# A change to a kernel

A Trainium2 kernel in raw Bass. Each change is traced through the code before it is run; then its result is given, and at the end why.

## The inputs

From the reference program:

~~~python
kernel_name = 'mk_decoder_preln_d1_seqx_r8_2d7449'
~~~

The reference program's inputs, by name, type and shape:

~~~text
x: float32 [2, 256, 512]
ctx_4096: float32 [2, 512, 512]
L0_attn_norm_w: float32 [512]
L0_attn_in_proj_w: float32 [18560, 512]
L0_attn_conv_w: float32 [10240, 4]
L0_attn_conv_b: float32 [10240]
L0_attn_dt_bias: float32 [128]
L0_attn_A_log: float32 [128]
L0_attn_Dp: float32 [128]
L0_attn_gnorm_w: float32 [8192]
L0_attn_out_proj_w: float32 [512, 8192]
L0_xattn_x1_scale: float32 [1]
L0_xattn_x1_zp: float32 [1]
L0_xattn_x2_scale: float32 [1]
L0_xattn_x2_zp: float32 [1]
L0_ffn_W_up: float32 [512, 512]
L0_ffn_gate_w: float32 [4, 512]
L0_ffn_expert_bias: float32 [4]
L0_ffn_lora_A: float32 [4, 8, 512]
L0_ffn_lora_B: float32 [4, 512, 8]
~~~

## The kernel

This version passes the check below. Parts that the changes do not touch are left out, as marked.

~~~python
from contextlib import ExitStack
import numpy as np
import concourse.bass as bass
from concourse import mybir
P = 128
D_MODEL = 512
KT = D_MODEL // P
TOK = 512
BLK = TOK // P
SEQS, SEQ = 2, 256
GROUPS = 8
PAIRS = 8
HEADS = 16
HD = 64
TILES = 2 * PAIRS + 2
CONVS = PAIRS + 2
WRING = 3
LEAD = 2
RING = 4
HALF = PAIRS // 2
TAPS = 4
PAD_TILES = 4
ROW = 32
EPS = 1e-5
MASKED = -1e30
EXPERTS, RANK = 4, 8
LORA = EXPERTS * RANK
ROUND = float(2 ** 23)
MID = 128.0
# ... lines 30 to 32 left out
ACT = mybir.ActivationFunctionType
ALU = mybir.AluOpType
AX_X = mybir.AxisListType.X
CREDIT = 2
O_CREDIT = 2 * BLK
A_CREDIT = BLK
def decoder_program(nc, x, w_in, conv_tab, d_tab, gn_tab, nw_tab, dtb_tab, alog_tab, w_out, ctx_in,
# ... lines 40 to 43 left out
    with ExitStack() as stack:
        def sem(name):
            return stack.enter_context(nc.semaphore(name))
# ... lines 47 to 49 left out
        def put(name, shape, dt, at=None):
            size = int(np.prod(shape[1:])) * (2 if dt == BF16 else 4)
            where = top[0] if at is None else at[0]
            t = nc.alloc_sbuf_tensor_at(name, shape, dt, offset=where)
            place[name] = where
            if at is None:
                top[0] = where + (size + 31) // 32 * 32
            else:
                at[0] = where + (size + 31) // 32 * 32
            return t
# ... lines 60 to 184 left out
        ps_p = [stack.enter_context(nc.psum_tensor(f"ps_p{i}", [P, TOK], F32)) for i in range(2)]
        ps_a = stack.enter_context(nc.psum_tensor("ps_a", [P, 2, TOK], F32))
        ps_t = stack.enter_context(nc.psum_tensor("ps_t", [P, TOK], F32))
        ps_y = stack.enter_context(nc.psum_tensor("ps_y", [P, TOK], F32))
        ps_o = stack.enter_context(nc.psum_tensor("ps_o", [P, TOK], F32))
        ps_x = stack.enter_context(nc.psum_tensor("ps_x", [P, TOK], F32))
# ... lines 191 to 283 left out
        def past(eng, s, count):
            if isinstance(count, int) and count < 1:
                return
            eng.wait_ge(s, count)
        def following(g, u, by):
            return (g + (u + by) // PAIRS, (u + by) % PAIRS)
        def exists(last, u, by):
            return not last or u + by < PAIRS
        def run_steps(eng, step):
            for u in range(HALF):
                step(0, u, False, True)
            with eng.Fori(0, GROUPS - 1) as g:
                for u in range(HALF, PAIRS):
                    step(g, u, False, False)
                for u in range(HALF):
                    step(g + 1, u, False, False)
            for u in range(HALF, PAIRS):
                step(GROUPS - 1, u, True, False)
        def hid_tile(u):
            return 2 + 2 * u
        def gate_tile(u):
            return 3 + 2 * u
        def conv_of(t):
            return t if t < 2 else 1 + t // 2
        def free_slot(g, u):
            return O_CREDIT + 2 * BLK * g - (BLK if u < HALF else 0)
        def turn_bank(k):
            return ps_t if k % 2 == 0 else ps_y
        def turn_bank_bf(k):
            return turn_bank(k)[:, 0:TOK // 2].bitcast(BF16)
        def bank_of(p, t):
            if isinstance(p, int) and p == 0 and t in (2, 3):
                return (ps_o, ps_x)[t - 2]
            return ps_p[t % 2]
# ... lines 318 to 321 left out
        def _(sp):
            def load_w(p, t):
                past(sp, w_lo_made, TILES * p + t - WRING + 1)
                sp.dma_start(w_raw[:, t % WRING, :],
                             w_in[bass.ds(TILES * p + t, 1)].rearrange("o p d -> p (o d)")
                             ).then_inc(w_in_s[t % WRING], 16)
            def load_wo(g, u):
                past(sp, wo_lo_made, CREDIT + PAIRS * g + u - 1)
                sp.dma_start(wo_raw[:, u % 2, :],
                             w_out[bass.ds(PAIRS * g + u, 1)].rearrange("o p d -> p (o d)")
                             ).then_inc(wo_in_s[u % 2], 16)
            def load_rows(g, u):
                past(sp, acs_spread, PAIRS * g + u - 1)
                for h in range(2):
                    sp.dma_start(rows[ROW * h:ROW * h + 2, u % 2, :].bitcast(F32),
                                 acs_rows[:, bass.ds(PAIRS * g + u, 1), h].rearrange("s o t -> s (o t)")
                                 ).then_inc(rows_in[u % 2], 16)
# ... lines 339 to 359 left out
            for t in range(2 + 2 * LEAD + WRING, 2 + 2 * LEAD + 5):
                load_w(0, t)
            def step(g, u, last, first):
                if exists(last, u, 2):
                    load_rows(*following(g, u, 2))
                if exists(last, u, LEAD):
                    load_w(*weights_ahead(g, u, 0))
                if exists(last, u, 2):
                    load_wo(*following(g, u, 2))
                if exists(last, u, LEAD):
                    load_w(*weights_ahead(g, u, 1))
                    if u == 5 and not last or u == 6:
                        load_w(*weights_ahead(g, u, 2))
            def weights_ahead(g, u, i):
                p, v = following(g, u, LEAD)
                t = hid_tile(v) + i - (1 if u == 6 else 0)
                return p, t + 5
# ... lines 377 to 391 left out
            sp.wait_ge(stored, 16 * BLK)
        @block.gpsimd
        def _(pool):
            nc.gpsimd.memset(half_f[:], -0.5).then_inc(pool_pre, 1)
            for ap in (ident, ident_bf):
                nc.gpsimd.memset(ap[:], 0.0).then_inc(pool_pre, 1)
            nc.gpsimd.memset(causal[:], 1.0).then_inc(pool_pre, 1)
            nc.gpsimd.memset(ones_f[:], 1.0).then_inc(pool_pre, 1)
            nc.gpsimd.memset(one_row[:], 1.0).then_inc(pool_pre, 1)
            pool.wait_ge(pool_pre, 6)
            for ap in (ident, ident_bf):
                nc.gpsimd.affine_select(out=ap[:], in_=ap[:], compare_op=ALU.not_equal, fill=1.0, base=0,
                                        pattern=[[-1, P]], channel_multiplier=1).then_inc(pool_pre, 1)
            nc.gpsimd.affine_select(out=causal[:], in_=causal[:], compare_op=ALU.is_ge, fill=0.0, base=0,
                                    pattern=[[1, P]], channel_multiplier=-1).then_inc(pool_pre, 1)
            pool.sem_inc(cdec_made, CREDIT)
            pool.sem_inc(y_lo_made, CREDIT)
            pool.wait_ge(vec_pre, V_VAR)
            nc.gpsimd.tensor_tensor(rstd_t[:], var_e[:], half_f[:], ALU.pow).then_inc(pool_pre, 1)
            pool.wait_ge(vec_pre, V_MS)
            nc.gpsimd.tensor_tensor(rms[:], ms_e[:], half_f[:], ALU.pow).then_inc(pool_pre, 1)
            for b in range(BLK):
                if b < 2:
                    pool.wait_ge(act_pre, A_HS + b)
                else:
                    pool.wait_ge(vec_pre, V_HS + b - 2)
                nc.gpsimd.tensor_tensor(acc[:, b, :], acc[:, b, :], xt[:, b, :], ALU.add
                                        ).then_inc(pool_pre, 1)
            def c_decayed(g, u):
                if u == 0:
                    pool.wait_ge(c_copied, g + 1)
                pool.wait_ge(e_made, PAIRS * g + u + 1)
                pool.wait_ge(y_made, CREDIT + PAIRS * g + u - 1)
                for h in range(2):
                    ins = nc.gpsimd.tensor_tensor(c_dec[:, u % 2, h], eacs[:, u % 2, h], c_cur[:], ALU.mult)
                ins.then_inc(cdec_made, 1)
            def low_part(g, u):
                pool.wait_ge(y_hi_made, PAIRS * g + u + 1)
                pool.wait_ge(o_made, free_slot(g, u))
                nc.gpsimd.tensor_tensor(y_lo[:, u, :], yg[:, u % 2, :], y_hi[:, u, :].bitcast(F32),
                                        ALU.subtract).then_inc(y_lo_made, 1)
            def norm(g):
                pool.wait_ge(ss_kept, g + 1)
                pool.wait_ge(o_added, A_CREDIT + 2 * BLK * g)
                nc.gpsimd.tensor_tensor(rstd_g[:], ss_g[:], half_f[:], ALU.pow).then_inc(rstd_made, 1)
            c_decayed(0, 0)
            def step(g, u, last, first):
                if exists(last, u, 1):
                    c_decayed(*following(g, u, 1))
                low_part(g, u)
                if u == 0 and not first:
                    norm(g - 1)
            run_steps(pool, step)
            norm(last_group)
            def inverse_deviation(i):
                b = slice(2 * (i % SEQS), 2 * (i % SEQS) + 2)
                pool.wait_ge(var_set, i + 1)
                nc.gpsimd.tensor_tensor(rstd_t[:, b], var_e[:, b], half_f[:, 0:2],
                                        ALU.pow).then_inc(rstd_set, 1)
            for i in range(SEQS):
                inverse_deviation(i)
            for i, (raw, hi, lo) in enumerate(((wz, wz_hi, wz_lo), (wup, wup_hi, wup_lo))):
                pool.wait_ge(f_hi_made, i + 1)
                nc.gpsimd.tensor_tensor(lo[:], raw[:], hi[:].bitcast(F32), ALU.subtract
                                        ).then_inc(f_lo_made, 1)
            for i in range(SEQS, 2 * SEQS):
                inverse_deviation(i)
        @block.scalar
        def _(act):
            act.sem_inc(ysq_made, CREDIT)
            act.sem_inc(prev_made, CREDIT)
            act.wait_ge(wdt_in, 16)
            nc.scalar.activation(wdt_hi[:], wdt_raw[:], ACT.Copy).then_inc(act_pre, 1)
            def hi_part(p, t):
                act.wait_ge(w_in_s[t % WRING], 96 * p + 16 * (t // WRING + 1))
                past(act, proj_made, TILES * p + t - WRING + 1)
                nc.scalar.activation(w_hi[:, t % WRING, :], w_raw[:, t % WRING, :],
                                     ACT.Copy).then_inc(w_hi_made, 1)
            act.wait_ge(pool_pre, G_CONST + 2)
            for b in range(2):
                act.wait_ge(vec_pre, V_ACC + b)
                nc.scalar.activation(hs[:, b, :], acc[:, b, :], ACT.Copy, scale=rms[:, b:b + 1]
                                     ).then_inc(act_pre, 1)
            hi_part(0, 0)
            act.wait_ge(tabs_in, 16 * 7)
            for k in range(KT):
                act.wait_ge(pe_pre, k + 1)
                nc.scalar.activation(h_hi[:, k, :], h_banks[k][:], ACT.Copy,
                                     scale=nw[:, k:k + 1]).then_inc(act_pre, 1)
            hi_part(0, 1)
            hi_part(0, 2)
            nc.scalar.activation(neg_a[:], alog[:], ACT.Exp).then_inc(act_pre, 1)
            act.wait_ge(pe_pre, PE_DT)
            nc.scalar.activation(dt_abs[:], ps_x[:], ACT.Abs, bias=dtb[:, 0:1]).then_inc(act_pre, 1)
            act.wait_ge(act_pre, A_ABS)
            nc.scalar.activation(ex[:], dt_abs[:], ACT.Exp, scale=-1.0).then_inc(act_pre, 1)
            def tap(p, t):
                i = conv_of(t)
                act.wait_ge(proj_made, TILES * p + t + 1)
                past(act, silu_made, CONVS * p + i - 1)
                nc.scalar.activation(cacc[:, i % 2].rearrange("c b t -> c (b t)"), bank_of(p, t)[:],
                                     ACT.Identity, bias=conv_g[:, i, TAPS:TAPS + 1],
                                     scale=conv_g[:, i, TAPS - 1:TAPS]).then_inc(tapped, 1)
            def tanh_conv(p, t):
                i = conv_of(t)
                act.wait_ge(conved, 3 * (CONVS * p + i) + 3)
                nc.scalar.activation(th[:, i % 2, :], cacc[:, i % 2].rearrange("c b t -> c (b t)"),
                                     ACT.Tanh).then_inc(conv_tanh, 1)
            def tanh_gate(p, u):
                act.wait_ge(proj_made, TILES * p + gate_tile(u) + 1)
                past(act, gate_made, PAIRS * p + u)
                nc.scalar.activation(thg[:], bank_of(p, gate_tile(u))[:], ACT.Tanh, scale=0.5).then_inc(gate_tanh, 1)
            def exp_rows(g, u):
                act.wait_ge(acs_spread, PAIRS * g + u + 1)
                act.wait_ge(cdec_made, CREDIT + PAIRS * g + u - 1)
                nc.scalar.activation(
                    eacs[:, u % 2], ps_a[:].rearrange("n h (b c i) -> n h b c i", b=SEQS, c=2)[:, :, :, 1, :],
                    ACT.Exp).then_inc(e_made, 1)
            def fall(g, u):
                if u == 0:
                    act.wait_ge(head_tabs, g + 1)
                act.wait_ge(acs_spread, PAIRS * g + u + 1)
                act.wait_ge(y_made, CREDIT + PAIRS * g + u - 1)
                for h in range(2):
                    for b in range(BLK):
                        ins = nc.scalar.activation(
                            decay[:, u % 2, h, b * P:(b + 1) * P], ps_a[:, h, b * P:(b + 1) * P], ACT.Relu,
                            scale=-1.0, bias=acs_g[:, b, 2 * u + h:2 * u + h + 1])
                ins.then_inc(fall_made, 1)
            def exp_decay(g, u):
                act.wait_ge(fall_made, PAIRS * g + u + 1)
                nc.scalar.activation(decay[:, u % 2], decay[:, u % 2], ACT.Exp, scale=-1.0
                                     ).then_inc(l_made, 1)
            def keep_state(g, u):
                act.wait_ge(state_made, CREDIT + PAIRS * g + u + 1)
                act.wait_ge(y_made, CREDIT + PAIRS * g + u - 1)
                nc.scalar.copy(prev[:, u % 2], ps_x[:, 0:2 * P].rearrange("n (b c) -> n b c", b=SEQS)
                               ).then_inc(prev_made, 1)
            def high_and_square(g, u):
                act.wait_ge(yg_made, PAIRS * g + u + 1)
                act.wait_ge(o_made, free_slot(g, u))
                nc.scalar.activation(y_hi[:, u, :], yg[:, u % 2, :], ACT.Copy).then_inc(y_hi_made, 1)
                act.wait_ge(ysum_made, CREDIT + PAIRS * g + u - 1)
                nc.scalar.activation(ysq[:, u % 2, :], yg[:, u % 2, :], ACT.Square).then_inc(ysq_made, 1)
            def hi_part_out(g, u):
                if u == 0:
                    act.wait_ge(out_tab_set, g + 1)
                act.wait_ge(wo_in_s[u % 2], 64 * g + 16 * (u // 2 + 1))
                act.wait_ge(o_made, free_slot(g, u))
                nc.scalar.activation(wo_hi[:, u, :], wo_raw[:, u % 2, :], ACT.Copy,
                                     scale=gn_g[:, u:u + 1]).then_inc(wo_hi_made, 1)
            def keep_bc(g):
                act.wait_ge(b_turned, g + 1)
                past(act, state_made, CREDIT + PAIRS * g)
                nc.scalar.copy(b_tok[:], ps_o[:, 0:2 * P].rearrange("n (b c) -> n b c", b=SEQS)
                               ).then_inc(btok_made, 1)
                act.wait_ge(silu_made, CONVS * g + 2)
                act.wait_ge(cdec_made, CREDIT + PAIRS * g)
                nc.scalar.copy(c_cur[:], c_t[:].rearrange("n (b c i) -> n b c i", b=SEQS, c=2)[:, :, 1, :]
                               ).then_inc(c_copied, 1)
            def keep_half(g, b):
                act.wait_ge(o_made, O_CREDIT + 2 * BLK * g + b + 1)
                nc.scalar.copy(o_part[:, b, :], ps_o[:]).then_inc(o_kept, 1)
            def context_scaled(q):
                act.wait_ge(scales_set, 1)
                act.wait_ge(ctx_in[q], 16)
                nc.scalar.activation(ctx_raw[:, q], ctx_raw[:, q], ACT.Relu, scale=inv[:, 1:2],
                                     bias=cst[:, 3:4]).then_inc(ctx_scaled, 1)
            def context_levels(q):
                act.wait_ge(ctx_rounded, q + 1)
                nc.scalar.activation(lvl2[:, q], ctx_raw[:, q], ACT.Identity, bias=unround[:, 0:1]
                                     ).then_inc(lvl2_made, 1)
            act.wait_ge(conv_tab_set, 1)
            for t in (0, 1):
                hi_part(0, t + WRING)
                tap(0, t)
            hi_part(0, 5)
            tanh_gate(0, 0)
            act.wait_ge(vec_pre, V_ACS)
            for b in range(SEQS):
                nc.scalar.activation(dtd_h[:, b, :], acs_h[:, 2 * b * P:(2 * b + 1) * P], ACT.Exp,
                                     scale=-1.0, bias=acs_h[:, (2 * b + 1) * P - 1:(2 * b + 1) * P]
                                     ).then_inc(act_pre, 1)
            act.wait_ge(pe_pre, PE_ACS_T)
            nc.scalar.activation(acs_all[:].rearrange("t b h -> t (b h)"), ps_y[:], ACT.Copy
                                 ).then_inc(act_pre, 1)
            act.wait_ge(pe_pre, PE_DT_T)
            nc.scalar.activation(dt_all[:].rearrange("t b h -> t (b h)"), ps_t[:], ACT.Copy
                                 ).then_inc(act_pre, 1)
            tanh_conv(0, 0)
            tanh_conv(0, 1)
            tap(0, 2)
            exp_rows(0, 0)
            hi_part(0, 6)
            tanh_conv(0, 2)
            fall(0, 0)
            keep_bc(0)
            exp_decay(0, 0)
            tap(0, 4)
            hi_part(0, 7)
            tanh_conv(0, 4)
            keep_state(0, 0)
            tanh_gate(0, 1)
            def step(g, u, last, first):
                near = exists(last, u, 1)
                ahead = exists(last, u, LEAD)
                p, v = following(g, u, LEAD)
                nxt = following(g, u, 1)
                if near:
                    exp_rows(*nxt)
                    fall(*nxt)
                if u == 7 and near:
                    keep_bc(nxt[0])
                if ahead:
                    hi_part(p, hid_tile(v) + 2 if u != 6 else 3)
                if u == 6 and not last:
                    tanh_conv(g + 1, 0)
                if near:
                    exp_decay(*nxt)
                hi_part_out(g, u)
                if last and u == 7:
                    context_scaled(0)
                high_and_square(g, u)
                if u == 6 and ahead:
                    tap(p, 1)
                    hi_part(p, 4)
                if ahead:
                    tap(p, hid_tile(v))
                if u == 6 and ahead:
                    tanh_conv(p, 1)
                    keep_state(*nxt)
                if ahead:
                    hi_part(p, hid_tile(v) + 3)
                    tanh_conv(p, hid_tile(v))
                if u >= HALF:
                    keep_half(g, u - HALF)
                if near and not (u == 6 and ahead):
                    keep_state(*nxt)
                if ahead:
                    tanh_gate(p, v)
                if u == 5 and not last:
                    hi_part(g + 1, 2)
                    act.wait_ge(conv_tab_set, g + 2)
                    tap(g + 1, 0)
            run_steps(act, step)
            context_levels(0)
            context_scaled(1)
            context_levels(1)
            def affine_stream(q):
                act.wait_ge(affine_set, q + 1)
                for b in (2 * q, 2 * q + 1):
                    nc.scalar.activation(n_t[:, b, :], acc[:, b, :], ACT.Identity, scale=aff[:, 0, b:b + 1],
                                         bias=aff[:, 1, b:b + 1]).then_inc(affine_made, 1)
            affine_stream(0)
            act.wait_ge(ffn_in, 80)
            act.wait_ge(o_made, O_CREDIT + 2 * BLK * GROUPS)
            for raw, hi in ((wz, wz_hi), (wup, wup_hi)):
                nc.scalar.activation(hi[:].rearrange("d k o -> d (k o)"), raw[:].rearrange("d k o -> d (k o)"),
                                     ACT.Copy).then_inc(f_hi_made, 1)
            affine_stream(1)
            nc.scalar.activation(lb_s[:], lb[:], ACT.Copy).then_inc(f_hi_made, 1)
            for i in range(2 * SEQS):
                q, j = divmod(i, 2)
                act.wait_ge(lvl1_turned, i + 1)
                nc.scalar.copy(lvl1_t[:, 2 * j:2 * j + 2, 2 * q * P:2 * (q + 1) * P],
                               turn_banks[j][:, 0:TOK // 2].bitcast(BF16).rearrange("d (k t) -> d k t", k=2)
                               ).then_inc(lvl1_kept, 1)
            for q in range(SEQS):
                act.wait_ge(shift_set, q + 1)
                for b in (2 * q, 2 * q + 1):
                    nc.scalar.activation(n_t[:, b, :], acc[:, b, :], ACT.Identity, scale=rstd_t[:, b:b + 1],
                                         bias=mshift[:, b:b + 1]).then_inc(n_made, 1)
                for j in range(2):
                    act.wait_ge(n_turned, 2 * q + j + 1)
                    nc.scalar.activation(n_hi[:, 2 * j:2 * j + 2, 2 * q * P:2 * (q + 1) * P],
                                         turn_banks[2 * q + j][:].rearrange("d (k t) -> d k t", k=2),
                                         ACT.Copy).then_inc(n_hi_made, 1)
            act.wait_ge(z_made, SEQS)
            nc.scalar.copy(z_t[:], ps_t[0:LORA + EXPERTS, :]).then_inc(zt_kept, 1)
        @block.tensor
        def _(pe):
            pe.sem_inc(y_made, CREDIT)
            pe.sem_inc(state_made, CREDIT)
            pe.sem_inc(o_made, O_CREDIT)
            pe.sem_inc(ss_summed, 1)
            def three(bank, stat_hi, stat_lo, mov_hi, mov_lo, first, last):
                nc.tensor.matmul(bank, stat_hi, mov_hi, start=first, stop=False)
                nc.tensor.matmul(bank, stat_lo, mov_hi, start=False, stop=False)
                return nc.tensor.matmul(bank, stat_hi, mov_lo, start=False, stop=last)
            pe.wait_ge(pool_pre, G_CONST)
            for k in range(KT):
                for b in range(BLK):
                    if k == 0:
                        if b < 2:
                            pe.wait_ge(act_pre, A_HS + b)
                        else:
                            pe.wait_ge(vec_pre, V_HS + b - 2)
                    ins = nc.tensor.transpose(h_banks[k][:, b * P:(b + 1) * P],
                                              hs[:, b, k * P:(k + 1) * P], ident[:])
                ins.then_inc(pe_pre, 1)
            pe.wait_ge(vec_pre, V_WDT)
            for k in range(KT):
                pe.wait_ge(vec_pre, V_HLO + k)
                ins = three(ps_x[:], wdt_hi[:, k * P:(k + 1) * P], wdt_lo[:, k * P:(k + 1) * P],
                            h_hi[:, k, :], h_lo[:, k, :], k == 0, k == KT - 1)
            ins.then_inc(pe_pre, 1)
            def project(p, t):
                pe.wait_ge(w_lo_made, TILES * p + t + 1)
                if isinstance(p, int) and p == 0 and t < 6:
                    if t == 3:
                        pe.wait_ge(vec_pre, V_DTX)
                    elif t > 3:
                        pe.wait_ge(conved, 3 * (t - 3))
                elif t == 0:
                    past(pe, conved, 3 * CONVS * p)
                elif t == 1:
                    past(pe, gate_made, PAIRS * p)
                elif t == 2:
                    past(pe, conved, 3 * (CONVS * p + 1))
                elif t == 3:
                    past(pe, conved, 3 * (CONVS * p + 2))
                elif t % 2 == 0:
                    pe.wait_ge(conved, 3 * (CONVS * p + conv_of(t)))
                else:
                    pe.wait_ge(gate_made, PAIRS * p + t // 2 - 1)
                s = t % WRING
                for k in range(KT):
                    w = slice(k * P, (k + 1) * P)
                    ins = three(bank_of(p, t)[:], w_hi[:, s, w], w_lo[:, s, w], h_hi[:, k, :], h_lo[:, k, :],
                                k == 0, k == KT - 1)
                ins.then_inc(proj_made, 1)
            def turn_hid(g, u):
                past(pe, hcd_made, PAIRS * g + u)
                pe.wait_ge(silu_made, CONVS * g + 2 + u + 1)
                for b in range(BLK):
                    ins = nc.tensor.transpose(ps_t[:, b * P:(b + 1) * P],
                                              hid[:, u % RING, b * P:(b + 1) * P], ident[:])
                ins.then_inc(hid_turned, 1)
            def spread(g, u):
                pe.wait_ge(rows_in[u % 2], 32 * HALF * g + 32 * (u // 2 + 1))
                past(pe, fall_made, PAIRS * g + u)
                for h in range(2):
                    r = slice(ROW * h, ROW * h + 2)
                    ins = nc.tensor.matmul(ps_a[:, h, :], ones_r[r, :], rows[r, u % 2, :], start=True, stop=True)
                ins.then_inc(acs_spread, 1)
            def states(g, u):
                pe.wait_ge(hcd_made, PAIRS * g + u + 1)
                if u == 0:
                    pe.wait_ge(cb_kept, g + 1)
                    pe.wait_ge(btok_made, g + 1)
                else:
                    pe.wait_ge(prev_made, CREDIT + PAIRS * g + u)
                if u == 1:
                    past(pe, ss_kept, g)
                for b in range(SEQS):
                    ins = nc.tensor.matmul(ps_x[:, b * P:(b + 1) * P], b_tok[:, b, :],
                                           hcd[:, u % 2, b, :], start=True, stop=True)
                ins.then_inc(state_made, 1)
            def scan(g, u):
                pe.wait_ge(m_made, PAIRS * g + u + 1)
                pe.wait_ge(hc_made, PAIRS * g + u + 1)
                pe.wait_ge(prev_made, CREDIT + PAIRS * g + u + 1)
                pe.wait_ge(cdec_made, CREDIT + PAIRS * g + u + 1)
                past(pe, y1_made, PAIRS * g + u)
                r = u % 2
                for b in range(BLK):
                    for h in range(2):
                        ch = slice(h * HD, (h + 1) * HD)
                        dst = ps_y[ch, b * P:(b + 1) * P]
                        ins = nc.tensor.matmul(dst, hc[:, r, b, ch], decay[:, r, h, b * P:(b + 1) * P],
                                               start=True, stop=(b % 2 == 0))
                    if b % 2 == 1:
                        for h in range(2):
                            ch = slice(h * HD, (h + 1) * HD)
                            dst = ps_y[ch, b * P:(b + 1) * P]
                            ins = nc.tensor.matmul(dst, prev[:, r, b // 2, ch], c_dec[:, r, h, b // 2, :],
                                                   start=False, stop=True)
                ins.then_inc(y_made, 1)
            def group_products(g):
                pe.wait_ge(silu_made, CONVS * g + 2)
                past(pe, o_kept, BLK * g - 1)
                for b in range(SEQS):
                    ins = nc.tensor.transpose(ps_o[:, b * P:(b + 1) * P],
                                              b_t[:, 2 * b * P:(2 * b + 1) * P], ident[:])
                ins.then_inc(b_turned, 1)
                past(pe, prev_made, CREDIT + PAIRS * g)
                for b in range(BLK):
                    ins = nc.tensor.matmul(ps_x[:, b * P:(b + 1) * P], b_t[:, b * P:(b + 1) * P],
                                           c_t[:, b * P:(b + 1) * P], start=True, stop=True)
                ins.then_inc(cb_made, 1)
            def sum_squares(g):
                pe.wait_ge(ysum_made, CREDIT + PAIRS * g + PAIRS)
                if not (isinstance(g, int) and g == last_group):
                    pe.wait_ge(prev_made, CREDIT + PAIRS * g + PAIRS + 1)
                for b in range(BLK):
                    ins = nc.tensor.matmul(ps_x[:, b:b + 1], ysum[:, b * P:(b + 1) * P], ones_f[:, 0:1],
                                           start=True, stop=True)
                ins.then_inc(ss_summed, 1)
            def out_half(g, half, b):
                if b == 0:
                    pe.wait_ge(y_lo_made, CREDIT + PAIRS * g + HALF * (half + 1))
                    pe.wait_ge(wo_lo_made, CREDIT + PAIRS * g + HALF * (half + 1))
                if half == 0 and b == 0:
                    pe.wait_ge(o_added, A_CREDIT + 2 * BLK * g)
                elif half == 0 or b == 0:
                    pe.wait_ge(o_kept, BLK * g + (b if half == 0 else BLK))
                else:
                    pe.wait_ge(o_added, A_CREDIT + 2 * BLK * g + 2 * b - 1)
                t = slice(b * P, (b + 1) * P)
                for u in range(HALF * half, HALF * (half + 1)):
                    ins = three(ps_o[:], y_hi[:, u, t], y_lo[:, u, t], wo_hi[:, u, :], wo_lo[:, u, :],
                                u % HALF == 0, u % HALF == HALF - 1)
                ins.then_inc(o_made, 1)
            def last_half(b, pairs):
                t = slice(b * P, (b + 1) * P)
                for u in pairs:
                    ins = three(tail_banks[b][:], y_hi[:, u, t], y_lo[:, u, t], wo_hi[:, u, :],
                                wo_lo[:, u, :], u == HALF, u == PAIRS - 1)
                return ins
            for t in range(4):
                project(0, t)
            pe.wait_ge(vec_pre, V_ACS)
            for b in range(BLK):
                ins = nc.tensor.transpose(ps_y[:, b * P:(b + 1) * P], acs_h[:, b * P:(b + 1) * P], ident[:])
            ins.then_inc(pe_pre, 1)
            for b in range(BLK):
                ins = nc.tensor.transpose(ps_t[:, b * P:(b + 1) * P], dt_h[:, b * P:(b + 1) * P], ident[:])
            ins.then_inc(pe_pre, 1)
            project(0, 4)
            spread(0, 0)
            pe.wait_ge(vec_pre, V_DTD)
            pe.wait_ge(gate_made, 1)
            for b in range(SEQS):
                ins = nc.tensor.transpose(ps_x[:, b * P:(b + 1) * P], dtd_h[:, b, :], ident[:])
            ins.then_inc(pe_pre, 1)
            pe.wait_ge(vec_pre, V_TOK)
            pe.wait_ge(act_pre, A_DT)
# ... lines 829 to 831 left out
            states(0, 0)
            def step(g, u, last, first):
                near = exists(last, u, 1)
                ahead = exists(last, u, LEAD)
                p, v = following(g, u, LEAD)
                nxt = following(g, u, 1)
                if near:
                    spread(*nxt)
                scan(g, u)
                if u == 0 and not first:
                    sum_squares(g - 1)
                if u == 7 and near:
                    group_products(nxt[0])
                if near:
                    turn_hid(*nxt)
                if u == 6 and ahead:
                    project(p, 1)
                if ahead:
                    project(p, hid_tile(v))
                if u == 7 and near:
                    pe.wait_ge(btok_made, g + 2)
                if u >= HALF:
                    out_half(g, 0, u - HALF)
                elif not first:
                    out_half(g - 1, 1, u)
                if near:
                    states(*nxt)
                if ahead:
                    project(p, gate_tile(v))
                if u == 5 and not last:
                    project(g + 1, 0)
            run_steps(pe, step)
            for b in range(BLK):
# ... lines 865 to 870 left out
                for u in range(HALF, PAIRS):
                    if b == 0 and u == HALF + 1:
                        sum_squares(last_group)
                    if b == 0 and u == PAIRS - 1:
                        pe.wait_ge(y_lo_made, CREDIT + PAIRS * GROUPS)
                        pe.wait_ge(wo_lo_made, CREDIT + PAIRS * GROUPS)
# ... lines 877 to 879 left out
            def column_sum(q):
                pe.wait_ge(lvl2_made, q + 1)
                for k in range(KT):
                    ins = nc.tensor.matmul(sum_banks[q][:], ones_bf[:], lvl2[:, q, k, :], start=(k == 0),
                                           stop=(k == KT - 1))
                ins.then_inc(col_summed, 1)
# ... lines 886 to 916 left out
            def forward(b, tiles=range(KT)):
                t = slice(b * P, (b + 1) * P)
                for k in tiles:
                    three(tail_banks[b][:], n_hi[:, k, t], n_lo[:, k, t], wup_hi[:, k, :], wup_lo[:, k, :],
                          k == 0, False)
            def add_lora(b):
                nc.tensor.matmul(tail_banks[b][:], zm_t[:, b, :], lb_s[:], start=False,
                                 stop=True).then_inc(f_made, 1)
            def turn_stream(q):
                for j in range(2):
                    if q == 0 and j == 0:
                        pe.wait_ge(rows_kept, 1)
                    elif q == 1:
# ... lines 930 to 938 left out
            def small_products(q):
                pe.wait_ge(n_lo_made, 2 * (q + 1))
                t = slice(2 * q * P, 2 * (q + 1) * P)
                for k in range(KT):
                    ins = three(ps_t[0:nz, t], wz_hi[:, k, :], wz_lo[:, k, :], n_hi[:, k, t], n_lo[:, k, t],
                                k == 0, k == KT - 1)
                ins.then_inc(z_made, 1)
# ... lines 946 to 971 left out
        def _(dve):
            pre = [0]
            def mark(ins):
                ins.then_inc(vec_pre, 1)
                pre[0] += 1
                return pre[0]
# ... lines 978 to 1012 left out
            def conv_table(p):
                past(dve, conved, 3 * CONVS * p)
                nc.vector.tensor_copy(conv_g[:], conv_all[:, bass.ds(p, 1)].rearrange(
                    "c o u k -> c (o u) k")).then_inc(conv_tab_set, 1)
                dve.wait_ge(conv_tab_set, p + 1)
            conv_table(0)
            def lo_part(p, t):
                dve.wait_ge(w_hi_made, TILES * p + t + 1)
                s = t % WRING
                nc.vector.tensor_tensor(w_lo[:, s, :], w_raw[:, s, :], w_hi[:, s, :].bitcast(F32),
                                        ALU.subtract).then_inc(w_lo_made, 1)
# ... lines 1024 to 1033 left out
            def conv(p, t):
                i = conv_of(t)
                c = CONVS * p + i
                dve.wait_ge(tapped, c + 1)
                src = bank_of(p, t)[:].rearrange("c (b t) -> c b t", b=SEQS)
                for j in range(1, TAPS):
                    if j > 1:
                        dve.wait_ge(conved, 3 * c + j - 1)
                    dst = cacc[:, i % 2, :, j:SEQ]
                    nc.vector.scalar_tensor_tensor(
                        out=dst, in0=src[:, :, 0:SEQ - j], scalar=conv_g[:, i, TAPS - 1 - j:TAPS - j],
                        in1=dst, op0=ALU.mult, op1=ALU.add).then_inc(conved, 1)
            def silu(p, t):
                i = conv_of(t)
                dve.wait_ge(conv_tanh, CONVS * p + i + 1)
                dst = hid[:, (i - 2) % RING, :] if i >= 2 else (b_t, c_t)[i][:]
                if i == 1:
                    past(dve, c_copied, p)
                nc.vector.scalar_tensor_tensor(
                    out=dst, in0=th[:, i % 2, :], scalar=1.0, in1=cacc[:, i % 2].rearrange("c b t -> c (b t)"),
                    op0=ALU.add, op1=ALU.mult).then_inc(silu_made, 1)
            def silu_gate(p, u):
                dve.wait_ge(gate_tanh, PAIRS * p + u + 1)
                nc.vector.scalar_tensor_tensor(out=gate[:, u % RING, :], in0=thg[:], scalar=1.0,
                                               in1=bank_of(p, gate_tile(u))[:], op0=ALU.add,
                                               op1=ALU.mult).then_inc(gate_made, 1)
# ... lines 1060 to 1073 left out
            def mix(g, u):
                dve.wait_ge(l_made, PAIRS * g + u + 1)
                if u == 0:
                    dve.wait_ge(cb_kept, g + 1)
                m = decay[:, u % 2]
                nc.vector.tensor_tensor(m, m, cb[:].rearrange("j b i -> j (b i)").unsqueeze(1).to_broadcast(
                    [P, 2, TOK]), ALU.mult).then_inc(m_made, 1)
            def gated(g, u):
                dve.wait_ge(y_made, CREDIT + PAIRS * g + u + 1)
                nc.vector.scalar_tensor_tensor(out=y1[:], in0=hid[:, u % RING, :], scalar=d_g[:, u:u + 1],
                                               in1=ps_y[:], op0=ALU.mult, op1=ALU.add).then_inc(y1_made, 1)
                dve.wait_ge(y1_made, PAIRS * g + u + 1)
                dve.wait_ge(ysq_made, CREDIT + PAIRS * g + u - 1)
                dve.wait_ge(y_lo_made, CREDIT + PAIRS * g + u - 1)
                nc.vector.tensor_tensor(yg[:, u % 2, :], y1[:], gate[:, u % RING, :],
                                        ALU.mult).then_inc(yg_made, 1)
            def add_squares(g, u):
                if u == 0:
                    return
                dve.wait_ge(ysq_made, CREDIT + PAIRS * g + u + 1)
                if u == 1:
                    dve.wait_ge(ss_summed, g + 1)
                    nc.vector.tensor_tensor(ysum[:], ysq[:, 0, :], ysq[:, 1, :], ALU.add
                                            ).then_inc(ysum_made, 2)
                else:
                    dve.wait_ge(ysum_made, CREDIT + PAIRS * g + u)
                    nc.vector.tensor_tensor(ysum[:], ysum[:], ysq[:, u % 2, :], ALU.add
                                            ).then_inc(ysum_made, 1)
            def lo_part_out(g, u):
                dve.wait_ge(wo_hi_made, PAIRS * g + u + 1)
                nc.vector.scalar_tensor_tensor(
                    out=wo_lo[:, u, :], in0=wo_raw[:, u % 2, :], scalar=gn_g[:, u:u + 1],
                    in1=wo_hi[:, u, :].bitcast(F32), op0=ALU.mult, op1=ALU.subtract
                ).then_inc(wo_lo_made, 1)
            def keep_squares(g):
                dve.wait_ge(ss_summed, g + 2)
                nc.vector.tensor_scalar(ss_g[:], ps_x[:, 0:BLK], 1.0 / (PAIRS * P), 4 * EPS, ALU.mult,
                                        ALU.add).then_inc(ss_kept, 1)
            def add_out(g, b):
                if b == 0:
                    dve.wait_ge(rstd_made, g + 1)
                dve.wait_ge(o_made, O_CREDIT + 2 * BLK * g + BLK + b + 1)
                nc.vector.tensor_tensor(o_part[:, b, :], ps_o[:], o_part[:, b, :], ALU.add
                                        ).then_inc(o_added, 1)
                dve.wait_ge(o_added, A_CREDIT + 2 * BLK * g + 2 * b + 1)
                nc.vector.scalar_tensor_tensor(
                    out=acc[:, b, :], in0=o_part[:, b, :], scalar=rstd_g[:, b:b + 1],
                    in1=acc[:, b, :], op0=ALU.mult, op1=ALU.add).then_inc(o_added, 1)
            def keep_cb(g):
                dve.wait_ge(cb_made, g + 1)
                nc.vector.tensor_tensor(cb[:], ps_x[:].rearrange("j (b i) -> j b i", b=BLK),
                                        causal[:].unsqueeze(1).to_broadcast([P, BLK, P]), ALU.mult
                                        ).then_inc(cb_kept, 1)
            def head_tables(g):
                h = bass.ds(HEADS * g, HEADS)
                nc.vector.tensor_copy(acs_g[:], acs_all[:, :, h])
                nc.vector.tensor_copy(dt_g[:], dt_all[:, :, h])
                nc.vector.tensor_copy(dtd_g[:], dtd_all[:, :, h]).then_inc(head_tabs, 1)
                dve.wait_ge(head_tabs, g + 1)
            def out_tables(g):
                past(dve, y1_made, PAIRS * g)
                dve.wait_ge(wo_lo_made, CREDIT + PAIRS * g)
                nc.vector.tensor_copy(d_g[:], d_all[:, bass.ds(g, 1)].rearrange("c o u -> c (o u)"))
                nc.vector.tensor_copy(gn_g[:], gn_all[:, bass.ds(g, 1)].rearrange("c o u -> c (o u)")
                                      ).then_inc(out_tab_set, 1)
                dve.wait_ge(out_tab_set, g + 1)
# ... lines 1140 to 1202 left out
            dve.wait_ge(pool_pre, G_RES)
            def step(g, u, last, first):
                near = exists(last, u, 1)
                ahead = exists(last, u, LEAD)
                p, v = following(g, u, LEAD)
                nxt = following(g, u, 1)
                if exists(last, u, LEAD - 1):
                    if u == 7:
                        silu(nxt[0], 1)
                        head_tables(nxt[0])
                    silu(nxt[0], hid_tile(nxt[1]))
                    silu_gate(*nxt)
                if u == 6 and not last:
                    lo_part(g + 1, 2)
                    conv(g + 1, 0)
                if u == 0:
                    out_tables(g)
                gated(g, u)
                if u == 0 and not first:
                    keep_squares(g - 1)
                if u == 7 and near:
                    keep_cb(nxt[0])
                if near:
                    tokens_hid(*nxt)
                if u == 6 and not last:
                    silu(g + 1, 0)
                if near:
                    mix(*nxt)
                if u == 6 and ahead:
                    conv(p, 1)
                    lo_part(p, 3)
                    lo_part(p, 4)
                elif ahead:
                    lo_part(p, hid_tile(v) + 2)
                lo_part_out(g, u)
                if ahead:
                    conv(p, hid_tile(v))
                add_squares(g, u)
                if ahead:
                    lo_part(p, hid_tile(v) + 3)
                if u < HALF and not first:
                    add_out(g - 1, u)
                if u == 5 and not last:
                    conv_table(g + 1)
                if last and u == 6:
                    scales()
            done = [0]
            def note(ins):
                ins.then_inc(vec_chain, 1)
                done[0] += 1
            def chain():
                dve.wait_ge(vec_chain, done[0])
            def context_rounded(q):
                dve.wait_ge(ctx_scaled, q + 1)
                v = ctx_raw[:, q]
                nc.vector.tensor_scalar(v, v, 255.0, ROUND, ALU.min, ALU.add).then_inc(ctx_rounded, 1)
# ... lines 1259 to 1278 left out
            def shift_mean(s):
                b = slice(2 * s, 2 * s + 2)
                dve.wait_ge(rstd_set, SEQS + s + 1)
                nc.vector.scalar_tensor_tensor(out=mshift[:, b], in0=mv[:, b, 0], scalar=-1.0,
                                               in1=rstd_t[:, b], op0=ALU.mult, op1=ALU.mult
                                               ).then_inc(shift_set, 1)
# ... lines 1285 to 1287 left out
            def variances(q):
                pair = (2 * q, 2 * q + 1)
                for b in pair[1:]:
                    note(nc.vector.bn_stats(stats[:, b, :], acc[:, b, :]))
                chain()
                for b in pair:
                    note(nc.vector.bn_aggr(mv[:, b, :], stats[:, b, :]))
                chain()
                nc.vector.tensor_scalar_add(var_e[:, 2 * q:2 * q + 2], mv[:, 2 * q:2 * q + 2, 1], EPS
                                            ).then_inc(var_set, 1)
            def affine(q):
                b = slice(2 * q, 2 * q + 2)
                dve.wait_ge(rstd_set, q + 1)
                note(nc.vector.tensor_scalar(aff[:, 0, b], rstd_t[:, b], inv[:, 0:1], None, ALU.mult))
                chain()
                note(nc.vector.scalar_tensor_tensor(out=aff[:, 1, b], in0=mv[:, b, 0], scalar=-1.0,
                                                    in1=aff[:, 0, b], op0=ALU.mult, op1=ALU.mult))
                chain()
                nc.vector.tensor_scalar(aff[:, 1, b], aff[:, 1, b], cst[:, 1:2], None, ALU.add
                                        ).then_inc(affine_set, 1)
# ... lines 1308 to 1327 left out
            def levels(q):
                pair = (2 * q, 2 * q + 1)
                for b in pair:
                    dve.wait_ge(affine_made, b + 1)
                    note(nc.vector.tensor_scalar(n_t[:, b, :], n_t[:, b, :], 0.0, 255.0, ALU.max, ALU.min))
                chain()
                for b in pair:
                    nc.vector.tensor_scalar(lvl1[:, b, :], n_t[:, b, :], ROUND, -(ROUND + MID), ALU.add,
                                            ALU.add).then_inc(lvl1_made, 1)
# ... lines 1337 to 1339 left out
            def column_sums(q):
                dve.wait_ge(col_summed, q + 1)
                nc.vector.tensor_scalar(col[:, q, :], sum_banks[q][:], s12[:, 1:2], s12[:, 3:4],
                                        ALU.mult, ALU.add).then_inc(col_kept, 1)
                dve.wait_ge(col_kept, q + 1)
            def add_sums(b):
                note(nc.vector.scalar_tensor_tensor(out=acc[:, b, :], in0=col[:, b // 2, :],
                                                    scalar=rsum[:, b:b + 1], in1=acc[:, b, :],
                                                    op0=ALU.add, op1=ALU.add))
                chain()
            def add_product(b):
                dve.wait_ge(x_made, b + 1)
                note(nc.vector.scalar_tensor_tensor(out=acc[:, b, :], in0=tail_banks[b][:],
                                                    scalar=s12[:, 0:1], in1=acc[:, b, :],
                                                    op0=ALU.mult, op1=ALU.add))
                chain()
                if b % 2 == 0:
                    note(nc.vector.bn_stats(stats[:, b, :], acc[:, b, :]))
            def low_part_stream(q):
                for j in range(2):
                    dve.wait_ge(n_hi_made, 2 * q + j + 1)
                    part = n_hi[:, 2 * j:2 * j + 2, 2 * q * P:2 * (q + 1) * P]
                    nc.vector.tensor_tensor(n_lo[:, 2 * j:2 * j + 2, 2 * q * P:2 * (q + 1) * P],
                                            turn_banks[2 * q + j][:].rearrange("d (k t) -> d k t", k=2),
                                            part.bitcast(F32), ALU.subtract).then_inc(n_lo_made, 1)
# ... lines 1365 to 1426 left out
G_CONST = 9
G_RES = G_CONST + 2 + BLK
A_WDT = 1
A_HS = A_WDT + 1
A_HHI = A_HS + 2
A_NEG = A_HHI + KT
A_ABS = A_NEG + 1
A_EX = A_ABS + 1
A_DTD = A_EX + SEQS
A_ACS = A_DTD + 1
A_DT = A_ACS + 1
V_VAR = 2 * BLK + 1
V_MS = V_VAR + 3
V_ACC = V_MS + 1
V_HS = V_ACC + BLK
V_WDT = V_HS + 2
V_HLO = V_WDT + 3
V_DTX = V_HLO + KT + 1
V_ACS = V_DTX + 5 + 5 + 3 + BLK
V_ACS_SPLIT = V_ACS + 2
V_DTD = V_ACS_SPLIT + 1
V_TOK = V_DTD + 1
PE_DT = KT + 1
PE_ACS_T = PE_DT + 1
PE_DT_T = PE_ACS_T + 1
PE_DTD_T = PE_DT_T + 1
def kernel(**inputs):
# ... lines 1454 to 1492 left out
    for name, value in arrays.items():
        value = np.ascontiguousarray(value)
        feeds["in_" + name] = value
        args.append(nc.dram_tensor("in_" + name, value.shape, F32, kind="ExternalInput").ap())
    acs_rows = nc.dram_tensor("acs_rows", (2, GROUPS * PAIRS, 2, TOK), F32, kind="Internal").ap()
    out = nc.dram_tensor("out", a["x"].shape, F32, kind="ExternalOutput").ap()
# ... lines 1499 to 1502 left out
~~~

## The check

Each version is built for the chip and then run in the instruction-level simulator with its race detector on. The run must end, and the outputs must be finite and agree with the reference within bounds. A version can fail by a data race, a semaphore race, a deadlock, NaN or inf, wrong values, a read of memory that it has not written, or a refusal by the build. The simulator fills memory that was never written with NaN and refuses most reads of bytes that still belong to an earlier tile. The race detector takes semaphore waits and drains, with what follows from them, as order. Queue order serves between TensorE's matmuls and transposes, except in the row-tile case below; on another engine it does not order a compute instruction's write after an earlier compute instruction's read, whatever the distance. It also counts as data races, when nothing orders them, two engines on one PSUM bank and 32-partition quadrant, reads included; two matmuls from different row tiles of one tiling mode into one bank and quadrant; and two Pool instructions in which different Q7 cores both read or both write the same 16 partitions, the cores being counted from each operand's start partition. A wait on an engine's compute instruction covers its earlier compute instructions. Most reads of SBUF or PSUM bytes last written under another tensor's name are refused, padding included.

## Change 1, to the kernel above

~~~diff
--- before.py
+++ after.py
@@ -589,8 +589,8 @@
             exp_decay(0, 0)
             tap(0, 4)
             hi_part(0, 7)
+            keep_state(0, 0)
             tanh_conv(0, 4)
-            keep_state(0, 0)
             tanh_gate(0, 1)
             def step(g, u, last, first):
                 near = exists(last, u, 1)
@@ -619,13 +619,14 @@
                     tap(p, hid_tile(v))
                 if u == 6 and ahead:
                     tanh_conv(p, 1)
+                if first or u == 6 and ahead:
                     keep_state(*nxt)
                 if ahead:
                     hi_part(p, hid_tile(v) + 3)
                     tanh_conv(p, hid_tile(v))
                 if u >= HALF:
                     keep_half(g, u - HALF)
-                if near and not (u == 6 and ahead):
+                if near and not (first or u == 6 and ahead):
                     keep_state(*nxt)
                 if ahead:
                     tanh_gate(p, v)
~~~

### Trace

1. Hunk 1 (ACT prologue): `keep_state(0, 0)` moves ahead of `tanh_conv(0, 4)`. Hunk 2 (ACT step): for `first` steps (g=0, u=0..3), `keep_state(*nxt)` moves ahead of `hi_part(p, hid_tile(v) + 3)` and `tanh_conv(p, hid_tile(v))`. Hunk 3 removes the later call for those steps. Touched: `prev[:, u % 2]`, `ps_x`, `prev_made`, with waits on `state_made` and `y_made`.

2. Count of calls. For `first`, u=0..3, `near` and `ahead` are true, so exactly one call is made, and `nxt` is (0,1)..(0,4). For u=6 with ahead the call is as before. For other steps `first` is False, so the conditions reduce to the old ones. At last, u=7, `near` is False and neither branch fires. `prev_made` totals are unchanged.

3. Does the prologue move deadlock? `keep_state(0,0)` waits for `state_made >= CREDIT + 1`, that is `states(0,0)` on PE. Before it on PE stand `project(0,0..3)`, two transposes, `project(0,4)`, `spread(0,0)`, the `ps_x` transposes of dtd_h, then the left-out lines 829 to 831, then `states(0, 0)`. The left-out lines plausibly hold `group_products(0)`, `turn_hid(0, 0)` and perhaps `project(0, 5)`.

4. What does `states(0,0)` need? `hcd_made >= 1`, `cb_kept >= 1`, `btok_made >= 1`. `btok_made` comes from `keep_bc(0)`, earlier on ACT. `cb_kept` comes from `keep_cb(0)` on DVE, which needs only `cb_made`. `hcd_made` comes from `tokens_hid(0,0)`, which needs `hid_turned`, hence `silu(0,2)`, hence `tanh_conv(0,2)`, earlier on ACT. If `project(0,5)` precedes it, that needs `conved >= 6`, `w_lo_made >= 6` and `hi_part(0,5)`, all from earlier ACT work.

5. Can DVE stand before `tokens_hid(0,0)` on something from `tanh_conv(0,4)`? That needs `silu(0,4)`, which the DVE step (0,0) performs: `silu(nxt[0], hid_tile(nxt[1]))` is `silu(0,4)` at the start of step 0. So the prologue does not issue `silu(0,4)`, and DVE before it never waits for `conv_tanh` 4. `tap(0,4)` is already issued before `keep_state`, so a DVE `conv(0,4)` in the prologue is fed as well, and so are `lo_part` calls to tile 7 by `hi_part(0,7)`. `hi_part(0,7)` needs `proj_made >= 5`. `tanh_gate(0,1)` also serves `silu_gate(0,1)`, in step 0. The prologue closes as far as printed lines show.

6. Step u=0, g=0: `keep_state(0,1)` needs `state_made >= 4`, so PE `states(0,1)` in PE step 0. PE step 0 order: `spread(0,1)`, `scan(0,0)`, `turn_hid(0,1)`, `project(0, hid_tile(2)=6)`, then `elif not first` skips `out_half`, then `states(0,1)`, then `project(0,7)`. `project(0,6)` needs `w_lo_made >= 7` (tile 6) and `conved >= 3*conv_of(6)=12`, that is four convs, tiles 0,1,2,4. Tile 6 weights: `hi_part(0,6)` is in the ACT prologue.

7. `states(0,1)` needs `hcd_made >= 2`: `tokens_hid(0,1)` on DVE in step 0, after `silu(0,4)`, `silu_gate(0,1)`, `out_tables(0)`, `gated(0,0)`. These need `tanh_conv(0,4)`, `tanh_gate(0,1)` (ACT prologue) and `y_made`. `turn_hid(0,1)` needs `silu_made >= 4`. `past(pe, ss_kept, g)` with g=0 returns at once. `prev_made >= 3` comes from the prologue.

8. Is anything DVE does before `tokens_hid(0,1)` dependent on the now-later ACT calls `hi_part(0,9)` or `tanh_conv(0,6)`? `lo_part(0, hid_tile(2)+2 = 8)` follows the tokens and takes `hi_part(0,8)`, ACT-earlier; `lo_part(0,9)` comes later. `gated(0,0)` needs `ysq_made >= 1` (credit 2) and `y_lo_made >= 1` (credit). No cycle.

9. Does ACT `tap(0,6)`, still before `keep_state`, behave as before? It precedes it in both versions and waits `proj_made >= 7`, PE before `states(0,1)`. Fine.

10. Steps u=1..3: `keep_state(0,u+1)` needs `states(0,u+1)`, preceded on PE by `project(0, 2u+6)`. For u=3, `project(0,12)` needs `w_lo_made >= 13`: `hi_part(0,12)` runs in step u=2 (10+2), and `lo_part(0,12)` likewise. `conved >= 3*conv_of(12)=21` means convs up to tile 10, done in step 2. `silu_made` for tile 10 needs `tanh_conv(0,10)` of step 2. `ps_x` readiness needs only `prev_made`.

11. Data hazards: `prev[:, 1]` overwritten for u+1=3 waits `y_made >= CREDIT+2`, so scan 0..1 done. `ps_x` written by `states(0,u+2)` waits for `prev_made`. `keep_half` reads `ps_o` and runs only for u >= 4, untouched. Do other engines rely on an ACT semaphore to cover `keep_state` or a moved neighbour?

12. `sum_squares(0)` and `group_products` name `prev_made` explicitly. `tanh_conv` covers itself by `conv_tanh`, whose only consumer is `silu`. `keep_state` moving earlier only strengthens later ACT signals; `w_hi_made` and `conv_tanh` now cover more. `tap(0,8)` rewrites `cacc[:, i%2]` after `past(act, silu_made, ...)`, unchanged. A consumer that took `prev_made` as cover for the moved `hi_part` or `tanh_conv` would lose it.

13. Is there such a consumer? `th` is read by `silu` after `conv_tanh`. `w_hi` is read by PE after `w_lo_made`, which DVE gives after `w_hi_made`. `cacc`, read by `tanh_conv`, is rewritten only by ACT `tap(i+2)`, gated on `silu_made`, which follows `conv_tanh`. `w_raw` reload waits `w_lo_made`. None relies on `prev_made`.

14. Forecast: the riskiest new access is the early `ps_x` read in step 0. It is closed by `act.wait_ge(state_made, CREDIT + PAIRS * g + u + 1)`, and by PE `states` not needing `hi_part(0,9)` or `tanh_conv(0,6)`. The residual doubt is the left-out prologue order. A pass is expected.

Verdict before the run: it passes the check (chance of passing: 89 in 100).

### Result

The version passed the check.

## Why change 1 passed

A near version deadlocked:

~~~text
DeadlockException: Deadlock detected!
simulate(): machine quiescent with 6 timeline(s) still parked — deadlock:
  The program has branches, so an instruction said to be still to come may never run.
  Core 0: PE is stuck at I-3145 (EventSemaphore, just before kernel.py:762): prev_made (Sem145) is 65 and must be >= 66. Everything found on this core that adds to it has run; ACT I-1690 (TensorCopy, kernel.py:528) is the last in program order.
  Core 0: DVE is stuck at I-4341 (TensorScalarPtr, kernel.py:1084): y_made (Sem146) is 65 and must be >= 66. PE I-3157 (Matmult, kernel.py:768) would add 1, but comes 12 instructions after I-3145, where PE is stuck.
[cut]
~~~

From that version to this one:

~~~diff
--- before.py
+++ after.py
@@ -627,5 +627,5 @@
                 if u >= HALF:
                     keep_half(g, u - HALF)
-                if near and not (first or u == 6):
+                if near and not (first or u == 6 and ahead):
                     keep_state(*nxt)
                 if ahead:
~~~

The easiest place to break is the pair of guards around `keep_state(*nxt)`: together they must fire exactly once on every step with a successor. The rule comes from the code: `scan` waits for `prev_made` at `CREDIT + PAIRS * g + u + 1`. The delicate step is g=7, u=6 in the last group. There `near` is true but `ahead` is false, since 6 + 2 is not below 8. The early guard `first or u == 6 and ahead` skips the call, so the late guard `near and not (first or u == 6 and ahead)` must make it, and it does.

The near version wrote `not (first or u == 6)`, so neither guard fired there. `prev_made` stopped at 2 + 63 = 65, while `scan(7, 7)` needs 2 + 56 + 7 + 1 = 66: the message's PE wait. `y_made` likewise stays at 65, and DVE waits for 66, the value of `gated(7, 7)`.

For the four `first` steps the earlier call makes no cycle in the printed lines. `states(*nxt)` precedes `project(p, gate_tile(v))` on PE, and the tokens precede `lo_part(p, hid_tile(v) + 3)` on DVE, so nothing before `state_made` needs the ACT work now placed later. `ps_x` is read after `state_made`, and `prev` is overwritten after the older scan's `y_made`.

On a chip. No chip run of this version is shown, and a pass in the simulator leaves that open.

The trace in hindsight. Step 2 decided the count by reducing both guards to the old ones outside `first`, though it never ran last u=6, the place the near version lost. Steps 6 to 10 closed the cycle question.

Step 1 says "Hunk 3 removes the later call"; the diff has two hunks, and that removal is in hunk 2. Step 13 says `cacc` "is rewritten only by ACT `tap(i+2)`"; DVE `conv` also writes it through `out=dst`. That write waits for `tapped`, so the conclusion stands.

Steps 3 to 5 rested on left-out prologue lines, and step 7 on `tokens_hid`, whose definition is left out; the pass settles in the simulator that no deadlock or reported race arises there.

To carry over. When a call is moved for some iterations by two complementary guards, evaluate both on the final iterations where `near` holds but `ahead` does not, and compare the total increments with the last wait. Then check that nothing ahead of the awaited signal needs work now queued behind the moved wait.
